# A change to a kernel

A Trainium2 kernel in raw Bass. Each change is traced through the code before it is run; then its result is given, and at the end why.

## The inputs

From the reference program:

~~~python
kernel_name = 'mk_metaformer_d2_conv_nhwc128_r2_41f5a6'
~~~

The reference program's inputs, by name, type and shape:

~~~text
x: float32 [1, 256, 256, 64]
L0_conv_mask: float32 [1, 256, 256]
L0_conv_ln_in_w: float32 [64]
L0_conv_ln_in_b: float32 [64]
L0_conv_w_ap: float32 [64, 64]
L0_conv_b_ap: float32 [64]
L0_conv_w_ag: float32 [64, 64]
L0_conv_b_ag: float32 [64]
L0_conv_w_bp: float32 [64, 64]
L0_conv_b_bp: float32 [64]
L0_conv_w_bg: float32 [64, 64]
L0_conv_b_bg: float32 [64]
L0_conv_ln_out_w: float32 [64]
L0_conv_ln_out_b: float32 [64]
L0_conv_w_z: float32 [64, 64]
L0_conv_b_z: float32 [64]
L0_conv_w_g: float32 [64, 64]
L0_conv_b_g: float32 [64]
L0_ffn_W: float32 [64, 64]
L0_ffn_V: float32 [64, 64]
L0_ffn_gamma: float32 [64]
L0_ffn_beta: float32 [64]
L1_conv_mask: float32 [1, 256, 256]
L1_conv_w_ap: float32 [64, 64]
L1_conv_b_ap: float32 [64]
L1_conv_w_ag: float32 [64, 64]
L1_conv_b_ag: float32 [64]
L1_conv_w_bp: float32 [64, 64]
L1_conv_b_bp: float32 [64]
L1_conv_w_bg: float32 [64, 64]
L1_conv_b_bg: float32 [64]
L1_conv_w_g: float32 [64, 64]
L1_conv_b_g: float32 [64]
L1_conv_w_z: float32 [64, 64]
L1_conv_b_z: float32 [64]
L1_conv_ln_in_w: float32 [64]
L1_conv_ln_in_b: float32 [64]
L1_conv_ln_out_w: float32 [64]
L1_conv_ln_out_b: float32 [64]
L1_ffn_router_w: float32 [64, 8]
L1_ffn_router_b: float32 [8]
L1_ffn_expert_w: float32 [8, 64, 64]
L1_ffn_expert_b: float32 [8, 64]
~~~

## The kernel

This version passes the check below. Parts that the changes do not touch are left out, as marked.

~~~python
from contextlib import ExitStack
import numpy as np
import concourse.bass as bass
from concourse import mybir
F32 = mybir.dt.float32
BF16 = mybir.dt.bfloat16
I32 = mybir.dt.int32
ALU = mybir.AluOpType
ACT = mybir.ActivationFunctionType
AX = mybir.AxisListType
P = 128
N = 256
C = 64
H = 2
R = 4
G = N // R
BLK = 32
NB = N // BLK
RB = NB // H
CH = 2
YROWS = 2 * R
YB = N // YROWS
E = 8
class Scope(ExitStack):
# ... lines 25 to 27 left out
    def sb(self, name, shape, dt=F32):
        return self.enter_context(self.nc.sbuf_tensor(f"{self.tag}_{name}", shape, dt))
    def ps(self, name, shape=(P, 512), dt=F32):
        return self.enter_context(self.nc.psum_tensor(f"{self.tag}_{name}", list(shape), dt))
    def sem(self, name):
        self.sems.append(self.nc.alloc_semaphore(f"{self.tag}_{name}"))
        return self.sems[-1]
# ... lines 35 to 39 left out
def over(ap, n):
    return ap.unsqueeze(len(ap.shape)).to_broadcast(list(ap.shape) + [n])
def constants(nc, ident, ones3, numbers):
    with Scope(nc, "cst") as m:
        made, rows_made = m.sem("made"), m.sem("rows_made")
        with nc.Block() as block:
            @block.vector
            def _(dve):
                dve.memset(ones3[:], 0.0).then_inc(rows_made, 1)
                dve.wait_ge(rows_made, 1)
                for q in range(3):
                    dve.memset(ones3[32 * q:32 * q + 1, :], 1.0).then_inc(rows_made, 1)
            @block.gpsimd
            def _(pool):
                pool.memset(ident[:], 0.0).then_inc(made, 1)
                pool.memset(numbers[:, 0:1], -0.5).then_inc(made, 1)
                pool.memset(numbers[:, 1:2], 1.0).then_inc(made, 1)
                pool.memset(numbers[:, 2:3], 1.5).then_inc(made, 1)
                pool.wait_ge(made, 4)
                pool.affine_select(out=ident[:], in_=ident[:], compare_op=ALU.not_equal, fill=1.0, base=0,
                                   pattern=[[-1, P]], channel_multiplier=1).then_inc(made, 1)
def center_weights(nc, tag, weights, ident, banks, biases=None):
    with Scope(nc, tag) as m:
        center = m.sb("center", [P, P])
        deal = m.sb("deal", [P, P]) if biases else None
        pc = banks
        step, centered = m.sem("step"), m.sem("centered")
        cuts = [(w, bias, at, min(at + 512, w.shape[1])) for w, bias in zip(weights, biases or weights)
                for at in range(0, w.shape[1], 512)]
        with nc.Block() as block:
            @block.vector
            def _(dve):
                if biases:
                    dve.memset(deal[:], 0.0)
                dve.memset(center[:], 0.0).then_inc(step, 1)
                dve.wait_ge(step, 1)
                for h in range(H):
                    if biases:
                        dve.memset(deal[32 * h:32 * h + 1, h * C:(h + 1) * C], 1.0 / C)
                    ins = dve.memset(center[h * C:(h + 1) * C, h * C:(h + 1) * C], -1.0 / C)
                ins.then_inc(step, 1)
                dve.wait_ge(step, 2)
                dve.tensor_tensor(center[:], center[:], ident[:], ALU.add).then_inc(step, 1)
                for n, (w, bias, a, b) in enumerate(cuts):
                    dve.wait_ge(centered, n + 1)
                    dve.tensor_copy(w[:, a:b], pc[n % 2][:, 0:b - a]).then_inc(step, 1)
            @block.tensor
            def _(pe):
                for n, (w, bias, a, b) in enumerate(cuts):
                    pe.wait_ge(step, 3 + max(n - 1, 0))
                    ins = pe.matmul(pc[n % 2][:, 0:b - a], center[:], w[:, a:b], start=True, stop=not biases)
# ... lines 91 to 167 stand in the diff
    scale, eps = kind
    stats = [m.sb(f"ln_stats{q}", [P, tiles // 2, 2, 3]) for q in range(2)]
    var = [m.sb(f"ln_var{q}", [P, tiles]) for q in range(2)]
    rstd = [m.sb(f"ln_rstd{q}", [P, tiles]) for q in range(2)]
    counted, var_made, known, scaled = (m.sem(n) for n in ("ln_counted", "ln_var_made", "ln_known", "ln_scaled"))
    def take_stats(dve, q, pairs, first):
        for k, pair in enumerate(pairs):
            ins = dve.bn_stats(stats[q][:, first + k].rearrange("p t s -> p (t s)"), pair.rearrange("p t c -> p c t"))
        if first + len(pairs) == tiles // 2:
            ins.then_inc(counted, 1)
    def finish_variances(dve, n, q):
        dve.wait_ge(counted, n + 1)
        dve.tensor_scalar(var[q][:].rearrange("p (k t) -> p k t", t=2), stats[q][:, :, :, 2], scale / C, eps,
                          ALU.mult, ALU.add).then_inc(var_made, 1)
    def find_variances(dve, n, q, pairs):
        take_stats(dve, q, pairs, 0)
        finish_variances(dve, n, q)
    def find_scales(pool, n, q):
        pool.wait_ge(var_made, n + 1)
        pool.tensor_tensor(rstd[q][:], var[q][:], numbers[:, 0:1].to_broadcast([P, tiles]), ALU.pow
                           ).then_inc(scaled if shifts else known, 1)
        if shifts:
            pool.wait_ge(scaled, n + 1)
            pool.tensor_tensor(shifts[q][:].rearrange("p (k t) -> p k t", t=2), stats[q][:, :, :, 1],
                               rstd[q][:].rearrange("p (k t) -> p k t", t=2), ALU.mult).then_inc(known, 1)
# ... lines 193 to 201 left out
        self.turn, self.base, self.looped, self.body = turn, base, looped, body
# ... lines 203 to 216 left out
def unit_steps(eng, step, first, last, head, tail, body=8):
# ... lines 218 to 225 left out
def fold_weights(nc, tag, packed, cols, weight, bank):
    with Scope(nc, tag) as m:
        pack = m.sb("pack", [P, P + 2 + cols])
        fold = m.sb("fold", [P, P])
        loaded, made, folded = m.sem("loaded"), m.sem("made"), m.sem("folded")
        with nc.Block() as block:
            @block.sync
            def _(sp):
                sp.dma_start(pack[:], packed).then_inc(loaded, 16)
            @block.vector
            def _(dve):
                dve.wait_ge(loaded, 16)
                dve.tensor_scalar(fold[:], pack[:, 0:P], pack[:, P:P + 1], pack[:, P + 1:P + 2], ALU.mult, ALU.add
                                  ).then_inc(made, 1)
                dve.wait_ge(folded, 1)
                dve.tensor_scalar(weight, bank[:, 0:cols], 1.0 / C, None, ALU.mult).then_inc(made, 1)
            @block.tensor
            def _(pe):
                pe.wait_ge(made, 1)
                pe.matmul(bank[:, 0:cols], fold[:], pack[:, P + 2:], start=True, stop=True).then_inc(folded, 1)
MAGIC = 0x5f3759df - (1 << 22) - (1 << 31)
def conv_project(nc, tag, x, mask, packed, a_res, b_dram, gate_dram, ident, numbers, parts=None):
    KINDS = 5
    COLS = KINDS * C
    HALF = P // 2
    CHUNKS = C // CH
    PIECES = 4
    PIECE = CHUNKS // PIECES
    PER = BLK // R
    B_STORED = 16 * H * PIECES
    T = H * R
    SCALE, EPS = DOUBLE
    with Scope(nc, tag) as m:
        weight = m.sb("weight", [P, COLS])
        tp = m.ps("tp")
# ... lines 261 to 268 left out
        stats = [m.sb(f"stats{q}", [P, 4, T, 3]) for q in range(2)]
        half_var = [m.sb(f"half_var{q}", [P, 4, T]) for q in range(2)]
        shifted = m.sb("shifted", [P, 4 * T], I32)
        guess = m.sb("guess", [P, 4 * T], I32)
        root = m.sb("root", [P, 4, T])
        rstd = [m.sb(f"rstd{q}", [P, 4, T]) for q in range(2)]
# ... lines 275 to 278 left out
        x_in = [m.sem(f"x_in{q}") for q in range(8)]
# ... lines 280 to 282 left out
        y_in, y_turned, summed = m.sem("y_in"), m.sem("y_turned"), m.sem("summed")
        counted, guessed, refined, scaled = (m.sem(n) for n in ("counted", "guessed", "refined", "scaled"))
        xn_act, xn_pool, xt_made, zt_made = (m.sem(n) for n in ("xn_act", "xn_pool", "xt_made", "zt_made"))
        v_made, sig_made, prod_made, masked, seen = (
            m.sem(n) for n in ("v_made", "sig_made", "prod_made", "masked", "seen"))
        REFINES = 14
        FIRST, LAST = -10, G + 4
# ... lines 290 to 294 left out
        def slot(u, i):
            return (u.n * R + i) % 3
        with nc.Block() as block:
# ... lines 298 to 478 left out
            def _(act):
                def normalise(u, part):
# ... lines 481 to 487 left out
                    for i in range(part * R // 2, (part + 1) * R // 2):
                        ins = act.activation(xn[u.mod(2)][:, i, 0, :], xs[u.mod(8)][:, 0, i, :], ACT.Identity,
                                             scale=rstd[q][:, k, i * H:i * H + 1], bias=lift[q][:, k, i * H:i * H + 1])
# ... lines 491 to 519 left out
            def _(pe):
                def turn_y(u):
# ... lines 522 to 525 left out
                    if (u - 1).real:
                        pe.wait_ge(summed, u.n)
# ... lines 528 to 530 left out
                def flip(u):
# ... lines 532 to 541 left out
                def project(u, i):
                    if not u.real:
                        return
                    if i == 0:
                        pe.wait_ge(zt_made, u.n + 1)
                        pe.sem_inc(seen, 1)
                    row = u.n * R + i
                    if row >= 3:
                        pe.wait_ge(prod_made, row - 2)
                        pe.sem_inc(seen, 1)
                    for h in range(H):
                        half = slice(h * HALF, (h + 1) * HALF)
                        pe.matmul(pv[slot(u, i)][:, h, 0:COLS], zt[u.mod(2)][half, i * P:(i + 1) * P], weight[half, :],
                                  start=True, stop=True).then_inc(v_made, 1)
                def step(s):
                    project(s, 0)
                    turn_y(s + 8)
                    project(s, 1)
                    flip(s + 1)
# ... lines 561 to 754 stand in the diff
        average = m.sb("average", [P, P])
        gamma_col, beta_col = m.sb("gamma", [P, 1]), m.sb("beta", [P, 1])
        xs = [m.sb(f"x{q}", [P, H, R, C]) for q in range(4)]
        xn = [m.sb(f"xn{q}", [P, R, H, C]) for q in range(2)]
        zt = [m.sb(f"zt{q}", [P, R * P]) for q in range(2)]
        find_variances, find_scales, rstd, known, (take_stats, finish_variances) = layer_norm(m, H * R, PLAIN, numbers)
        batch = m.sb("batch", [P, G, 6])
        moments = m.sb("moments", [P, 2])
        means, diff, var = m.sb("means", [P, 1]), m.sb("diff", [P, 1]), m.sb("var", [P, 1])
        inv = m.sb("inv", [P, 1])
        tp = [m.ps(f"tp{q}") for q in range(2)]
        po = [m.ps(f"po{q}") for q in range(2)]
        pm = m.ps("pm")
        pm2 = m.ps("pm2")
        x_in = [m.sem(f"x_in{q}") for q in range(4)]
        w_in, zeroed, w_made = m.sem("w_in"), m.sem("zeroed"), m.sem("w_made")
        xn_made, xt_made, zt_made, o_made, wx_made, counted = (
            m.sem(n) for n in ("xn_made", "xt_made", "zt_made", "o_made", "wx_made", "counted"))
        end = m.sem("end")
        inv_made = m.sem("inv_made")
        averaged = m.sem("averaged")
        with nc.Block() as block:
            @block.sync
            def _(sp):
                sp.wait_ge(zeroed, 1)
                for h in range(H):
                    sp.dma_start(weight[h * C:(h + 1) * C, h * C:(h + 1) * C], w_t).then_inc(w_in, 16)
                    sp.dma_start(gamma_col[h * C:(h + 1) * C, :], gamma.unsqueeze(1)).then_inc(w_in, 16)
                    sp.dma_start(beta_col[h * C:(h + 1) * C, :], beta.unsqueeze(1)).then_inc(w_in, 16)
                sp.wait_ge(w_in, 16 * 3 * H)
            @block.vector
            def _(dve):
                dve.memset(weight[:], 0.0).then_inc(zeroed, 1)
        center_weights(nc, tag + "c", [weight[:]], ident, po)
        with nc.Block() as block:
            @block.sync
            def _(sp):
                sp.sem_inc(xn_made, 4)
                with sp.Fori(0, G // 4) as t:
                    for j in range(4):
                        n = t * 4 + j
                        sp.wait_ge(xn_made, n + 1)
                        sp.dma_start(xs[j][:], x[:, :, bass.ds(n * R, R), :]).then_inc(x_in[j], 16)
            @block.vector
            def _(dve):
                at = 0
                for a in range(H):
                    for b in range(H):
                        cols = average[:, a * C:(a + 1) * C]
# ... lines 804 to 810 left out
                def measure(n, t, j):
                    dve.wait_ge(x_in[j], 16 * (t + 1))
                    take_stats(dve, j % 2, [xs[j][:, h, i:i + 2, :] for h in range(H) for i in range(0, R, 2)], 0)
# ... lines 814 to 818 left out
                def count(u):
# ... lines 820 to 855 left out
            def _(pool):
                find_scales(pool, 0, 0)
                find_scales(pool, 1, 1)
                find_scales(pool, 2, 0)
                def unit(u, t, j, ahead):
                    if ahead > 2:
                        find_scales(pool, u + 3, (j + 3) % 2)
                quads(pool, unit)
                pool.wait_ge(end, 2 * H + 6)
                pool.tensor_tensor(inv[:], inv[:], numbers[:, 0:1], ALU.pow).then_inc(inv_made, 1)
            @block.tensor
            def _(pe):
                def flip(n, q):
                    pe.wait_ge(xn_made, n + 5)
                    for i in range(R):
                        ins = pe.transpose(tp[q][:, i * P:(i + 1) * P], xn[q][:, i].rearrange("p h c -> p (h c)"),
                                           ident[:])
                    ins.then_inc(xt_made, 1)
# ... lines 874 to 902 left out
def scan(nc, tag, v_t, wx, scale, shift, y_dram):
    STEPS = 64
    SH = P // STEPS
    CHUNKS = N * H * SH
    WARM = 16
    NY = 8
# ... lines 909 to 921 left out
        pc = m.ps("count")
        v_in, zeroed, started, product, summed, y_made, ends_made, check, counted, again_made = (
            m.sem(n) for n in ("v_in", "zeroed", "started", "product", "summed", "y_made", "ends_made", "check",
                               "counted", "again_made"))
        seen = m.sem("seen")
        CHECKS = 5
        stored = [m.sem(f"stored{q}") for q in range(2)]
# ... lines 929 to 940 left out
        def sweeps(eng, run, sets_flag=False):
# ... lines 942 to 1063 left out
def experts(nc, tag, x, packed, selector, out, ident, numbers):
    T = H * R
    EP = E // 2
    F16 = mybir.dt.float16
    HALF = P // 2
    with Scope(nc, tag) as m:
        pack = m.sb("pack", list(packed.shape))
        cut = {}
        at = 0
        for name, width in EXPERT_PACK:
# ... lines 1074 to 1079 left out
        rest = [m.sb(f"rest{q}", [P, H, R, C]) for q in range(4)]
# ... lines 1081 to 1085 left out
        stats = [m.sb(f"stats{q}", [P, T, 3]) for q in range(2)]
        var = [m.sb(f"var{q}", [P, T]) for q in range(2)]
        rstd = [m.sb(f"rstd{q}", [P, T]) for q in range(2)]
# ... lines 1089 to 1091 left out
        below = m.sb("below", [P, T4, E])
        first = m.sb("first", [P, T4, E])
# ... lines 1094 to 1102 left out
        tp = m.ps("tp")
        rt = m.ps("routing")
        po = m.ps("po")
        tb = m.ps("tb")
        pb = [m.ps(f"spread{q}") for q in range(4)]
        loaded, folded, weights_made = (m.sem(n) for n in ("loaded", "folded", "weights_made"))
        with nc.Block() as block:
            @block.sync
            def _(sp):
                sp.dma_start(pack[:], packed).then_inc(loaded, 16)
                sp.dma_start(select[:].rearrange("p h e c -> p (h e c)"), selector).then_inc(loaded, 16)
            @block.tensor
            def _(pe):
                pe.wait_ge(loaded, 32)
                pe.matmul(pb[0][:, 0:EP * C], cut["center"], cut["expert"], start=True, stop=False)
                pe.matmul(pb[0][:, 0:EP * C], cut["deal"], cut["expert_bias"], start=False, stop=True)
                pe.matmul(pb[1][:, 0:H * E], cut["center"], cut["router"], start=True, stop=False)
                pe.matmul(pb[1][:, 0:H * E], cut["deal"], cut["router_bias"], start=False, stop=True
                          ).then_inc(folded, 1)
            @block.vector
            def _(dve):
                dve.wait_ge(folded, 1)
                dve.tensor_copy(expert[:].rearrange("p e c -> p (e c)"), pb[0][:, 0:EP * C]).then_inc(weights_made, 1)
                dve.tensor_copy(router[:], pb[1][:, 0:H * E]).then_inc(weights_made, 1)
        x_in = [m.sem(f"x_in{q}") for q in range(4)]
        rest_in = [m.sem(f"rest_in{q}") for q in range(4)]
        stored = [m.sem(f"stored{q}") for q in range(4)]
        doubled = [m.sem(f"doubled{q}") for q in range(8)]
        counted, var_made, scaled, multiplied, known, xn_made, xt_made, zt_made, l_made, l_copied = (
            m.sem(n) for n in ("counted", "var_made", "scaled", "multiplied", "known", "xn_made", "xt_made", "zt_made", "l_made", "l_copied"))
# ... lines 1133 to 1136 left out
        e_made, y_copied, y_turned, out_made, seen = (
            m.sem(n) for n in ("e_made", "y_copied", "y_turned", "out_made", "seen"))
        RANK_STEPS, WEIGH_STEPS = 8, 6
        DVE_BLOCKS = 8
        FIRST, LAST, HEAD, TAIL = -12, G + 1, 14, 16
# ... lines 1142 to 1147 left out
        with nc.Block() as block:
# ... lines 1149 to 1389 left out
                def store(u):
                    if not u.real:
                        return
                    act.wait_ge(out_made, u.n + 1)
                    act.dma_start(out[:, :, row_block(u), :], rest[u.mod(4)][:]).then_inc(stored[u.mod(4)], 16)
# ... lines 1395 to 1409 left out
            def _(pe):
# ... lines 1411 to 1441 left out
                def spread_out(u, p):
# ... lines 1443 to 1450 left out
                    rows = wt16[(u.base // 4) % 2][:, u.mod(4) * P:(u.mod(4) + 1) * P]
# ... lines 1452 to 1497 left out
EXPERT_PACK = [("center", P), ("deal", P), ("expert", E // 2 * C), ("router", H * E), ("expert_bias", E // 2 * C),
               ("router_bias", H * E), ("rank", E), ("lower", 1), ("far", 1)]
def pack_experts(router_w, router_b, expert_w, expert_b):
    eye = np.eye(H, dtype=np.float32)
    ones = np.ones((C, C), np.float32)
    part = {
# ... lines 1504 to 1518 left out
    packed = np.concatenate([part[name] for name, _ in EXPERT_PACK], 1)
    row = np.arange(P)
    pick_h, pick_e = row % 16 // E, row % E
    h, e, half = np.arange(H)[:, None, None], 2 * np.arange(E // 2)[None, :, None], (np.arange(P) // C)[None, None, :]
    selector = (pick_h[:, None, None, None] == h) & (pick_e[:, None, None, None] == e + half)
    return packed, selector.reshape(P, -1).astype(np.float16)
def pack_conv(w):
    names = ("ag", "bg", "g", "ap", "bp")
    packed = np.zeros((P, P + 2 + 5 * C), np.float32)
    packed[0:C, 0:P] = np.tile(C * np.eye(C, dtype=np.float32) - 1.0, (1, 2))
    packed[0:C, P] = w["ln_in_w"]
    packed[0:C, P + 1] = w["ln_in_b"]
    packed[C, P + 1] = 1.0
# ... lines 1532 to 1539 stand in the diff
    b_dram = scratch("b_scratch", [H, C // CH, P, H, RB, BLK, CH])
    gate_dram = scratch("gate_scratch", [P, H, N, C])
    t0 = scratch("after_conv0", [P, H, N, C])
    y_dram = scratch("scan_scratch", [P, YB, P, YROWS])
    t1 = scratch("after_scan", [P, H, N, C])
    t2 = scratch("after_conv1", [P, H, N, C])
    with ExitStack() as s:
        ident = s.enter_context(nc.sbuf_tensor("ident", [P, P], F32))
        ones3 = s.enter_context(nc.sbuf_tensor("ones3", [P, P], BF16))
# ... lines 1549 to 1559 stand in the diff
                    scan_input(nc, "si", t0, a["L0_ffn_W_t"], a["L0_ffn_gamma"], a["L0_ffn_beta"], wx, scale, shift,
                               ident, numbers)
                    scan(nc, "sc", a["L0_ffn_V_t"], wx, scale, shift, y_dram)
        experts(nc, "ex", t2, a["expert_pack"], a["expert_select"], out, ident, numbers)
def kernel(**inputs):
    import concourse.bacc as bacc
    from concourse.bass_utils import run_bass_kernel_spmd
    arrays = {}
    for name, value in inputs.items():
        v = np.asarray(value)
        if name == "x":
            v = v.reshape(N, H, P, C).transpose(2, 1, 0, 3)
        elif name.endswith("_mask"):
# ... lines 1573 to 1581 stand in the diff
    nc = bacc.Bacc("TRN2", target_bir_lowering=False, num_devices=1)
    aps = {k: nc.dram_tensor("in_" + k, v.shape, mybir.dt.from_np(v.dtype), kind="ExternalInput").ap()
           for k, v in arrays.items()}
    out = nc.dram_tensor("out_0", (P, H, N, C), F32, kind="ExternalOutput").ap()
    build(nc, aps, out)
    r = run_bass_kernel_spmd(nc, [{"in_" + k: v for k, v in arrays.items()}], core_ids=[0])
    return r.results[0]["out_0"].transpose(2, 1, 0, 3).reshape(1, N, N, C)
~~~

## The check

Each version is built for the chip and then run in the instruction-level simulator with its race detector on. The run must end, and the outputs must be finite and agree with the reference within bounds. A version can fail by a data race, a semaphore race, a deadlock, NaN or inf, wrong values, a read of memory that it has not written, or a refusal by the build. The simulator fills memory that was never written with NaN and refuses most reads of bytes that still belong to an earlier tile.

## Change 1, to the kernel above

~~~diff
--- before.py
+++ after.py
@@ -91,77 +91,6 @@
                     if biases:
                         ins = pe.matmul(pc[n % 2][:, 0:b - a], deal[:], bias[:, a:b], start=False, stop=True)
                     ins.then_inc(centered, 1)
-def prepare_weights(nc, tag, weight, bias3, blocks, gain, offset, ident):
-    width = len(blocks) * H * C
-    with Scope(nc, tag) as m:
-        gain_col = m.sb("gain_col", [P, 1])
-        offset_col = m.sb("offset_col", [P, 1])
-        offset_rows = m.sb("offset_rows", [P, P])
-        bias_rows = m.sb("bias_rows", [P, width])
-        part = [m.sb(f"part{q}", [P, width], BF16) for q in range(3 if bias3 is not None else 0)]
-        folded = [m.ps(f"folded{q}") for q in range(2)]
-        zeroed, loaded, rows, summed, step = (m.sem(n) for n in ("zeroed", "loaded", "rows", "summed", "step"))
-        n_loads = len(blocks) * (H + 1) + 2 * H
-        cuts = [(at, min(at + 512, width)) for at in range(0, width, 512)]
-        with nc.Block() as block:
-            @block.sync
-            def _(sp):
-                sp.wait_ge(zeroed, 3)
-                for k, (matrix, bias) in enumerate(blocks):
-                    for h in range(H):
-                        at = (k * H + h) * C
-                        sp.dma_start(weight[h * C:(h + 1) * C, at:at + C], matrix).then_inc(loaded, 16)
-                    at = k * H * C
-                    sp.dma_start(bias_rows[0:65:32, at:at + H * C].rearrange("q (h c) -> q h c", h=H),
-                                 bias.unsqueeze(0).unsqueeze(0).to_broadcast([3, H, C])).then_inc(loaded, 16)
-                for h in range(H):
-                    sp.dma_start(gain_col[h * C:(h + 1) * C, :], gain.unsqueeze(1)).then_inc(loaded, 16)
-                    sp.dma_start(offset_col[h * C:(h + 1) * C, :], offset.unsqueeze(1)).then_inc(loaded, 16)
-            @block.tensor
-            def _(pe):
-                pe.wait_ge(rows, 1)
-                for q, (a, b) in enumerate(cuts):
-                    pe.matmul(folded[q][:, 0:b - a], offset_rows[:], weight[:, a:b],
-                              start=True, stop=True).then_inc(summed, 1)
-            @block.vector
-            def _(dve):
-                dve.memset(weight[:], 0.0).then_inc(zeroed, 1)
-                dve.memset(bias_rows[:], 0.0).then_inc(zeroed, 1)
-                dve.memset(offset_rows[:], 0.0).then_inc(zeroed, 1)
-                if bias3 is not None:
-                    dve.memset(bias3[:], 0.0).then_inc(step, 1)
-                dve.wait_ge(loaded, 16 * n_loads)
-                dve.wait_ge(zeroed, 3)
-                for q in range(3):
-                    ins = dve.tensor_copy(offset_rows[:, 32 * q:32 * q + 1], offset_col[:])
-                ins.then_inc(rows, 1)
-                dve.wait_ge(summed, len(cuts))
-                for q, (a, b) in enumerate(cuts):
-                    ins = dve.tensor_tensor(bias_rows[:, a:b], bias_rows[:, a:b], folded[q][:, 0:b - a], ALU.add)
-                ins.then_inc(step, 1)
-                dve.tensor_scalar(weight[:], weight[:], gain_col[:], None, ALU.mult).then_inc(step, 1)
-                if bias3 is None:
-                    dve.wait_ge(step, 2)
-                    columns = bias_rows[:].rearrange("p (k h c) -> p k h c", h=H, c=C)
-                    for h in range(H):
-                        dve.memset(columns[32 * h:32 * h + 1, :, 1 - h, :], 0.0)
-                    return
-                at = 3
-                dve.wait_ge(step, at)
-                for q in range(3):
-                    dve.tensor_copy(part[q][:], bias_rows[:]).then_inc(step, 1)
-                    at += 1
-                    dve.wait_ge(step, at)
-                    if q < 2:
-                        dve.tensor_tensor(bias_rows[:], bias_rows[:], part[q][:], ALU.subtract).then_inc(step, 1)
-                        at += 1
-                        dve.wait_ge(step, at)
-                cols = bias3.shape[1]
-                for q in range(3):
-                    ins = dve.tensor_copy(bias3[32 * q:32 * q + 32, :], part[q][32 * q:32 * q + 32, 0:cols])
-                ins.then_inc(step, 1)
-        center_weights(nc, tag + "c", [weight[:]], ident, folded,
-                       [bias_rows[:]] if bias3 is None else None)
 PLAIN = (1.0, 1e-5)
 DOUBLE = (1.0 + 1e-5, 1e-11)
 def layer_norm(m, tiles, kind, numbers, shifts=None):
@@ -561,194 +490,286 @@
                     project(s, 2)
                     project(s, 3)
                 run(pe, step)
-def conv_combine(nc, tag, x, w, a_res, b_dram, gate_dram, out, ident, ones3, numbers):
-    TI = P
-    TILES = [(h, ih) for h in range(H) for ih in range(N // TI)]
-    STEPS = 16
-    SR = TI // STEPS
-    SC = C // STEPS
-    SUBS = SC // CH
-    BUFS = 3
-    TURN = 2 * BUFS
+def newton(pool, numbers, guess, half_var, root, rstd, done, base):
+    three_halves = numbers[:, 2:3].to_broadcast(list(rstd.shape))
+    for k in range(3):
+        was = guess if k == 0 else rstd
+        for j, (out, a, b, op) in enumerate([(root, was, was, ALU.mult), (root, root, half_var, ALU.mult),
+                                             (root, root, three_halves, ALU.subtract), (rstd, was, root, ALU.mult)]):
+            if j or k:
+                pool.wait_ge(done, base + 4 * k + j)
+            pool.tensor_tensor(out, a, b, op).then_inc(done, 1)
+def conv_combine(nc, tag, x, packed, a_res, b_dram, gate_dram, out, ident, ones3, numbers):
+    CHUNKS = C // CH
+    SR = 8
+    STEPS = N // SR
     PAIRS = SR // 2
-    ROUNDS = len(TILES) + 1
-    last_step = len(TILES) * STEPS - 1
+    QUAD = 4 * SR
+    LAST = H * STEPS
+    ROOTS = 12
+    LEAD = 6
+    SAFE = STEPS - 4
     rows = [t.rearrange("p h i c -> p (h i) c") for t in (x, gate_dram, out)]
     with Scope(nc, tag) as m:
         weight = m.sb("weight", [P, H * C])
         bias3 = m.sb("bias3", [P, C], BF16)
-        prepare_weights(nc, tag + "p", weight, bias3, [(w["w_z"], w["b_z"])], w["ln_out_w"], w["ln_out_b"], ident)
-        ptile = [m.sb(f"p{q}", [P, TI, C]) for q in range(2)]
-        bch = [m.sb(f"bch{q}", [P, H, P, CH]) for q in range(BUFS)]
-        gs = [m.sb(f"g{q}", [P, SR, C]) for q in range(2)]
-        pn = m.sb("pn", [P, SR, C])
-        pt = m.sb("pt", [P, PAIRS * P])
-        find_variances, find_scales, rstd, known, _ = layer_norm(m, SR, PLAIN, numbers)
-        psum = [m.ps(f"sum{q}") for q in range(2)]
+        po = [m.ps(f"po{q}") for q in range(2)]
+        fold_projection(nc, tag + "w", packed, weight, bias3, po)
+        ptile = m.sb("p", [P, N, C])
+        room = [m.sb(f"room{q}", [P, 512]) for q in range(6)]
+        stats = m.sb("stats", [P, 4, SR, 3])
+        half_var = m.sb("half_var", [P, QUAD])
+        shifted = m.sb("shifted", [P, QUAD], I32)
+        guess = m.sb("guess", [P, QUAD], I32)
+        root = m.sb("root", [P, QUAD])
+        rstd = [m.sb(f"rstd{q}", [P, 4, SR]) for q in range(2)]
+        psum = [m.ps(f"sum{q}") for q in range(3)]
         tp = [m.ps(f"tp{q}") for q in range(2)]
-        po = [m.ps(f"po{q}") for q in range(2)]
-        b_in = [m.sem(f"b_in{j}") for j in range(BUFS)]
+        gs = room[4:6]
+        b_in = [m.sem(f"b_in{q}") for q in range(6)]
+        x_in = [m.sem(f"x_in{q}") for q in range(4)]
+        g_in = [m.sem(f"g_in{q}") for q in range(2)]
         chunk_used, p_made = m.sem("chunk_used"), m.sem("p_made")
-        x_in = [m.sem(f"x_in{q}") for q in range(2)]
-        g_in = [m.sem(f"g_in{q}") for q in range(2)]
-        pn_made, pt_made, pt_copied, o_made, gated, added, stored = (
-            m.sem(n) for n in ("pn_made", "pt_made", "pt_copied", "o_made", "gated", "added", "stored"))
-        def rounds(eng, body):
-            for r in range(ROUNDS):
-                for q in range(2):
-                    body(r, 0, q, q == 0, False, (0, (r * STEPS + q) * SUBS))
-                with eng.Fori(0, (STEPS - 4) // TURN) as turn:
-                    for k in range(TURN):
-                        body(r, turn * BUFS + (1 + k // 2), k % 2, False, False, (turn, (r * STEPS + 2 + k) * SUBS))
-                for q in range(2):
-                    body(r, STEPS // 2 - 1, q, False, q == 1, (0, ((r + 1) * STEPS - 2 + q) * SUBS))
-        def chunk(at, j):
-            turn, number = at
-            return (number + j) % BUFS, turn * (TURN * SUBS // BUFS) + (number + j) // BUFS
-        def now(part, r, t, q):
-            if r > 0:
-                half = t + (r - 1) * (STEPS // 2)
-                part(half * 2 + q, half, q, r - 1)
-        def behind(part, r, t, q, first):
-            if r > 0 and not (r == 1 and first):
-                half = t + (r - 1) * (STEPS // 2) - (1 - q)
-                part(half * 2 + 1 - q, half, 1 - q, r - 2 if first else r - 1)
-        def before(part, r, t, q, last):
-            if r == 1 and isinstance(t, int) and t == 0 and q == 0:
-                part(0, 0, 0, 0)
-            if r > 0 and not (r == ROUNDS - 1 and last):
-                half = t + (r - 1) * (STEPS // 2) + q
-                part(half * 2 + 1 - q, half, 1 - q, r if last else r - 1)
-        def at_end(part):
-            part(last_step, last_step // 2, 1, len(TILES) - 1)
-        def slot(n, tile, i=None):
-            at = (n - tile * STEPS) * SR
-            return bass.ds(at, SR) if i is None else bass.ds(at + i, 2)
+        counted, guessed, refined = m.sem("counted"), m.sem("guessed"), m.sem("refined")
+        pn_made, flipped, pt_copied, o_made, gated, added = (
+            m.sem(n) for n in ("pn_made", "flipped", "pt_copied", "o_made", "gated", "added"))
+        stored_early, stored_late, stored, seen = (
+            m.sem(n) for n in ("stored_early", "stored_late", "stored", "seen"))
+        def buffer(k):
+            if k < CHUNKS:
+                return k % 6, k // 6, k - 6
+            t = k - CHUNKS
+            q = t % 2
+            first_half = len(range(q, CHUNKS, 6))
+            return q, first_half + t // 2, k - 2 if t >= 2 else max(range(q, CHUNKS, 6))
+        def pn(n):
+            return room[2 if n < STEPS or n % 2 == 0 else 0][:].rearrange("p (i c) -> p i c", c=C)
+        def pt(n):
+            return room[3 if n < STEPS or n % 2 == 0 else 1]
+        def spare(n):
+            return 1 if n <= STEPS else 2
+        def p_rows(n, i, count):
+            at = n % STEPS * SR + i
+            if n < STEPS:
+                return ptile[:, at:at + count, :]
+            return a_res[:, 0, :, at:at + count].rearrange("p c i -> p i c")
+        def x_rows(n):
+            return ptile[:, n % STEPS * SR:(n % STEPS + 1) * SR, :]
         with nc.Block() as block:
             @block.sync
             def _(sp):
-                sp.sem_inc(chunk_used, BUFS)
-                def body(r, t, q, first, last, at):
-                    if r < len(TILES):
-                        for j in range(SUBS):
-                            s = t * 2 + q
-                            buf, _ = chunk(at, j)
-                            sp.wait_ge(chunk_used, (s + r * STEPS) * SUBS + j + 1)
-                            sp.dma_start(bch[buf][:].rearrange("p k j c -> p (k j c)"),
-                                         b_dram[TILES[r][0], bass.ds(s * SUBS + j, 1)]
-                                         .rearrange("n p k b j c -> p (n k b j c)")).then_inc(b_in[buf], 16)
-                rounds(sp, body)
+                def load_b(k):
+                    q, _, last = buffer(k)
+                    if last >= 0:
+                        sp.wait_ge(chunk_used, last + 1)
+                    sp.dma_start(room[q][:], b_dram[k // CHUNKS, k % CHUNKS].rearrange("p k b j c -> p (k b j c)")
+                                 ).then_inc(b_in[q], 16)
+                def load_x(n):
+                    if n < STEPS:
+                        sp.wait_ge(pn_made, n + 1)
+                    elif n % STEPS < SAFE:
+                        sp.wait_ge(stored_early, 16 * SAFE)
+                    else:
+                        sp.wait_ge(stored_late, 16 * (STEPS - SAFE))
+                    if n >= 4:
+                        sp.sem_inc(seen, 1)
+                        sp.wait_ge(added, n - 3)
+                        sp.sem_inc(seen, 1)
+                    sp.dma_start(x_rows(n), rows[0][:, n * SR:(n + 1) * SR, :]).then_inc(x_in[n % 4], 16)
+                for k in range(CHUNKS + 2):
+                    load_b(k)
+                for n in range(STEPS):
+                    load_x(n)
+                    if n + 2 < CHUNKS:
+                        load_b(CHUNKS + n + 2)
+                for n in range(STEPS, LAST):
+                    load_x(n)
             @block.tensor
             def _(pe):
-                pe.sem_inc(pt_made, 1)
-                def add_up(r, s, q, chunks):
-                    _, ih = TILES[r]
-                    n = s + r * STEPS
-                    pe.wait_ge(p_made, n + 1)
-                    for j in range(SUBS):
-                        buf, before_it = chunk(chunks, j)
-                        pe.wait_ge(b_in[buf], (before_it + 1) * 16)
-                        for c in range(CH):
-                            at = (j * CH + c) * TI
-                            for k in range(H):
-                                ins = pe.matmul(psum[q][:, at:at + TI], bch[buf][:, k, :, c],
-                                                a_res[:, k, bass.ds(s * SC + j * CH + c, 1), ih * TI:(ih + 1) * TI],
-                                                start=k == 0, stop=k == H - 1)
-                        ins.then_inc(chunk_used, 1)
-                def flip(n, half, q, tile):
+                def add_up(k):
+                    q, before_it, _ = buffer(k)
+                    b = room[q][:].rearrange("p (k j c) -> p k j c", k=H, c=CH)
+                    pe.wait_ge(b_in[q], (before_it + 1) * 16)
+                    if k >= 3:
+                        pe.wait_ge(p_made, k - 2)
+                    for c in range(CH):
+                        for half in range(H):
+                            ins = pe.matmul(psum[k % 3][:, c * N:(c + 1) * N], b[:, half, :, c],
+                                            a_res[:, half, k % CHUNKS * CH + c, :], start=half == 0, stop=half == H - 1)
+                    ins.then_inc(chunk_used, 1)
+                def flip(n):
                     pe.wait_ge(pn_made, n + 1)
+                    if n >= 2:
+                        pe.wait_ge(pt_copied, n - 1)
                     for j in range(PAIRS):
-                        ins = pe.transpose(tp[q][:, j * P:(j + 1) * P],
-                                           pn[:, 2 * j:2 * j + 2, :].rearrange("p i c -> p (i c)"), ident[:])
-                    ins.then_inc(pt_made, 1)
-                def project(n, half, q, tile):
+                        ins = pe.transpose(tp[n % 2][:, j * P:(j + 1) * P],
+                                           pn(n)[:, 2 * j:2 * j + 2, :].rearrange("p i c -> p (i c)"), ident[:])
+                    ins.then_inc(flipped, 1)
+                def project(n):
                     pe.wait_ge(pt_copied, n + 1)
-                    pe.wait_ge(gated, n + 1)
-                    pe.matmul(po[q][:], ones3[:], bias3[:].unsqueeze(1).to_broadcast([P, SR, C]),
+                    if n >= 2:
+                        pe.wait_ge(gated, n - 1)
+                    pe.matmul(po[n % 2][:], ones3[:], bias3[:].unsqueeze(1).to_broadcast([P, SR, C]),
                               start=True, stop=True)
                     for j in range(PAIRS):
-                        ins = pe.matmul(po[q][:, j * 2 * C:(j + 1) * 2 * C], pt[:, j * P:(j + 1) * P], weight[:],
+                        ins = pe.matmul(po[n % 2][:, j * 2 * C:(j + 1) * 2 * C], pt(n)[:, j * P:(j + 1) * P], weight[:],
                                         start=False, stop=True, skip_group_check=True)
                     ins.then_inc(o_made, 1)
-                def body(r, t, q, first, last, at):
-                    if r < len(TILES):
-                        add_up(r, t * 2 + q, q, at)
-                    behind(project, r, t, q, first)
-                    now(flip, r, t, q)
-                rounds(pe, body)
-                at_end(project)
+                for k in range(CHUNKS):
+                    add_up(k)
+                for n in range(STEPS):
+                    add_up(CHUNKS + n)
+                    if n:
+                        project(n - 1)
+                    flip(n)
+                project(STEPS - 1)
+                for n in range(STEPS, LAST):
+                    flip(n)
+                    if n > STEPS:
+                        project(n - 1)
+                project(LAST - 1)
             @block.vector
             def _(dve):
-                dve.sem_inc(gated, 2)
-                def measure(n, half, q, tile):
-                    dve.wait_ge(p_made, (tile + 1) * STEPS + 2)
-                    find_variances(dve, n, q, [ptile[tile % 2][:, slot(n, tile, i), :] for i in range(0, SR, 2)])
-                def scale(n, half, q, tile):
-                    dve.wait_ge(known, n + 1)
-                    dve.wait_ge(pt_made, n + 1)
-                    dve.tensor_tensor(pn[:], ptile[tile % 2][:, slot(n, tile), :], over(rstd[q][:], C),
-                                      ALU.mult).then_inc(pn_made, 1)
-                def gate(n, half, q, tile):
+                def measure(n):
+                    dve.wait_ge(p_made, CHUNKS if n < STEPS else 2 * CHUNKS)
+                    if n % 4 == 0 and n:
+                        dve.wait_ge(guessed, n // 4 * 3 - 2)
+                    for i in range(0, SR, 2):
+                        ins = dve.bn_stats(stats[:, n % 4, i:i + 2, :].rearrange("p t s -> p (t s)"),
+                                           p_rows(n, i, 2).rearrange("p t c -> p c t"))
+                    ins.then_inc(counted, 1)
+                    if n % 4 == 3:
+                        first_guess(n // 4)
+                def first_guess(quad):
+                    dve.wait_ge(counted, quad * 4 + 4)
+                    if quad:
+                        dve.wait_ge(refined, quad * ROOTS)
+                    dve.tensor_scalar(half_var[:], stats[:, :, :, 2].rearrange("p n i -> p (n i)"), 0.5 / C, 0.5e-5,
+                                      ALU.mult, ALU.add).then_inc(guessed, 1)
+                    dve.wait_ge(guessed, quad * 3 + 1)
+                    dve.tensor_scalar(shifted[:], half_var[:].bitcast(I32), 1, None, ALU.logical_shift_right
+                                      ).then_inc(guessed, 1)
+                    dve.wait_ge(guessed, quad * 3 + 2)
+                    dve.tensor_scalar(guess[:], shifted[:], -1, MAGIC, ALU.mult, ALU.add).then_inc(guessed, 1)
+                def scale(n):
+                    dve.wait_ge(refined, (n // 4 + 1) * ROOTS)
+                    if n:
+                        dve.wait_ge(flipped, n + 1 - spare(n))
+                    else:
+                        dve.wait_ge(chunk_used, CHUNKS)
+                    dve.tensor_tensor(pn(n), p_rows(n, 0, SR), over(rstd[n // 4 % 2][:, n % 4, :], C), ALU.mult
+                                      ).then_inc(pn_made, 1)
+                def gate(n):
                     dve.wait_ge(o_made, n + 1)
-                    dve.wait_ge(g_in[q], (half + 1) * 16)
-                    flat = gs[q][:].rearrange("p i c -> p (i c)")
-                    dve.tensor_tensor(flat, po[q][:], flat, ALU.mult).then_inc(gated, 1)
-                def body(r, t, q, first, last, at):
-                    before(measure, r, t, q, last)
-                    now(scale, r, t, q)
-                    behind(gate, r, t, q, first)
-                rounds(dve, body)
-                at_end(gate)
+                    dve.wait_ge(g_in[n % 2], (n // 2 + 1) * 16)
+                    dve.tensor_tensor(gs[n % 2][:], po[n % 2][:], gs[n % 2][:], ALU.mult).then_inc(gated, 1)
+                for half in range(H):
+                    for n in range(half * STEPS, half * STEPS + LEAD):
+                        measure(n)
+                    for n in range(half * STEPS, (half + 1) * STEPS):
+                        scale(n)
+                        if n + LEAD < (half + 1) * STEPS:
+                            measure(n + LEAD)
+                        if n % STEPS:
+                            gate(n - 1)
+                    gate(n)
             @block.gpsimd
             def _(pool):
-                def rescaling(n, half, q, tile):
-                    find_scales(pool, n, q)
-                def add(n, half, q, tile):
-                    pool.wait_ge(gated, n + 3)
-                    pool.wait_ge(x_in[q], (half + 1) * 16)
-                    at = ptile[tile % 2][:, slot(n, tile), :]
-                    pool.tensor_tensor(at, at, gs[q][:], ALU.add).then_inc(added, 1)
-                def body(r, t, q, first, last, at):
-                    before(rescaling, r, t, q, last)
-                    behind(add, r, t, q, first)
-                rounds(pool, body)
-                at_end(add)
+                def refine(quad):
+                    pool.wait_ge(guessed, quad * 3 + 3)
+                    if quad >= 2:
+                        pool.wait_ge(pn_made, (quad - 1) * 4)
+                    newton(pool, numbers, guess[:].bitcast(F32), half_var[:], root[:],
+                           rstd[quad % 2][:].rearrange("p n i -> p (n i)"), refined, quad * ROOTS)
+                def add(n):
+                    pool.wait_ge(gated, n + 1)
+                    pool.wait_ge(x_in[n % 4], (n // 4 + 1) * 16)
+                    pool.tensor_tensor(x_rows(n), x_rows(n), gs[n % 2][:].rearrange("p (i c) -> p i c", c=C), ALU.add
+                                       ).then_inc(added, 1)
+                for half in range(H):
+                    refine(half * STEPS // 4)
+                    for n in range(half * STEPS, (half + 1) * STEPS):
+                        if n % 4 == 2 and n + 4 < (half + 1) * STEPS:
+                            refine(n // 4 + 1)
+                        if n % STEPS:
+                            add(n - 1)
+                    add(n)
             @block.scalar
             def _(act):
-                act.sem_inc(p_made, 2)
-                def fetch_gate(n, q):
-                    act.dma_start(gs[q][:], rows[1][:, bass.ds(n * SR, SR), :]).then_inc(g_in[q], 16)
-                fetch_gate(0, 0)
-                fetch_gate(1, 1)
-                def take_sums(r, s, q):
-                    n = s + r * STEPS
-                    act.wait_ge(chunk_used, (n + 1) * SUBS + BUFS)
-                    act.activation(ptile[r % 2][:, :, bass.ds(s * SC, SC)].rearrange("p i c -> p c i"),
-                                   psum[q][:].rearrange("p (c i) -> p c i", c=SC), ACT.Copy).then_inc(p_made, 1)
-                def take_flipped(n, half, q, tile):
-                    act.wait_ge(pt_made, n + 2)
-                    act.activation(pt[:], tp[q][:], ACT.Copy).then_inc(pt_copied, 1)
-                    act.dma_start(ptile[tile % 2][:, slot(n, tile), :],
-                                  rows[0][:, bass.ds(n * SR, SR), :]).then_inc(x_in[q], 16)
-                def store(n, half, q, tile):
+                def take_sums(k):
+                    act.wait_ge(chunk_used, k + 1)
+                    c0 = k % CHUNKS * CH
+                    to = ptile[:, :, c0:c0 + CH].rearrange("p i c -> p c i") if k < CHUNKS else a_res[:, 0, c0:c0 + CH, :]
+                    act.activation(to, psum[k % 3][:].rearrange("p (c i) -> p c i", c=CH), ACT.Copy).then_inc(p_made, 1)
+                def fetch_gate(n):
+                    if n >= LAST:
+                        return
+                    act.dma_start(gs[n % 2][:].rearrange("p (i c) -> p i c", c=C), rows[1][:, n * SR:(n + 1) * SR, :]
+                                  ).then_inc(g_in[n % 2], 16)
+                def take_flipped(n):
+                    act.wait_ge(flipped, n + 1)
+                    if n:
+                        act.wait_ge(o_made, n + 1 - spare(n))
+                    act.activation(pt(n)[:], tp[n % 2][:], ACT.Copy).then_inc(pt_copied, 1)
+                def store(n):
                     act.wait_ge(added, n + 1)
-                    act.dma_start(rows[2][:, bass.ds(n * SR, SR), :],
-                                  ptile[tile % 2][:, slot(n, tile), :]).then_inc(stored, 16)
-                    if not isinstance(n, int) or n + 2 <= last_step:
-                        fetch_gate(n + 2, q)
-                def body(r, t, q, first, last, at):
-                    if first:
-                        behind(store, r, t, q, first)
-                        if 2 <= r < len(TILES):
-                            act.wait_ge(stored, 16 * STEPS * (r - 1))
-                    if r < len(TILES):
-                        take_sums(r, t * 2 + q, q)
-                    now(take_flipped, r, t, q)
-                    if not first:
-                        behind(store, r, t, q, first)
-                rounds(act, body)
-                at_end(store)
-                act.wait_ge(stored, 16 * (last_step + 1))
+                    act.dma_start(rows[2][:, n * SR:(n + 1) * SR, :], x_rows(n)).then_inc(
+                        stored_early if n < SAFE else stored_late if n < STEPS else stored, 16)
+                    fetch_gate(n + 2)
+                for k in range(CHUNKS):
+                    take_sums(k)
+                fetch_gate(0)
+                fetch_gate(1)
+                for n in range(STEPS):
+                    take_sums(CHUNKS + n)
+                    take_flipped(n)
+                    if n:
+                        store(n - 1)
+                for n in range(STEPS, LAST):
+                    store(n - 1) if n == STEPS else None
+                    take_flipped(n)
+                    if n > STEPS:
+                        store(n - 1)
+                store(LAST - 1)
+                act.wait_ge(stored, 16 * STEPS)
+def fold_projection(nc, tag, packed, weight, bias3, banks):
+    with Scope(nc, tag) as m:
+        pack = m.sb("pack", [P, 2 * P + 2 + C])
+        fold = m.sb("fold", [P, P])
+        offset = m.sb("offset", [P, P])
+        rest = [m.sb(f"rest{q}", [P, C]) for q in range(2)]
+        part = [m.sb(f"part{q}", [P, C], BF16) for q in range(3)]
+        loaded, made, folded = m.sem("loaded"), m.sem("made"), m.sem("folded")
+        center, matrix, below = pack[:, 0:P], pack[:, P:2 * P], pack[:, 2 * P + 2:]
+        with nc.Block() as block:
+            @block.sync
+            def _(sp):
+                sp.dma_start(pack[:], packed).then_inc(loaded, 16)
+            @block.tensor
+            def _(pe):
+                pe.wait_ge(made, 2)
+                pe.matmul(banks[0][:, 0:P], fold[:], matrix, start=True, stop=True).then_inc(folded, 1)
+                pe.matmul(banks[1][:, 0:C], offset[:], below, start=True, stop=True).then_inc(folded, 1)
+            @block.vector
+            def _(dve):
+                dve.wait_ge(loaded, 16)
+                dve.tensor_scalar(fold[:], center, pack[:, 2 * P:2 * P + 1], None, ALU.mult).then_inc(made, 1)
+                dve.tensor_copy(offset[:], pack[:, 2 * P + 1:2 * P + 2].to_broadcast([P, P])).then_inc(made, 1)
+                dve.wait_ge(folded, 2)
+                dve.tensor_scalar(weight[:], banks[0][:, 0:P], 1.0 / C, None, ALU.mult).then_inc(made, 1)
+                was = banks[1][:, 0:C]
+                for q in range(3):
+                    dve.tensor_copy(part[q][:], was).then_inc(made, 1)
+                    dve.wait_ge(made, 4 + 2 * q)
+                    if q < 2:
+                        dve.tensor_tensor(rest[q][:], was, part[q][:], ALU.subtract).then_inc(made, 1)
+                        dve.wait_ge(made, 5 + 2 * q)
+                        was = rest[q][:]
+                dve.memset(bias3[:], 0.0).then_inc(made, 1)
+                dve.wait_ge(made, 9)
+                for q in range(3):
+                    ins = dve.tensor_copy(bias3[32 * q:32 * q + 32, :], part[q][32 * q:32 * q + 32, :])
+                ins.then_inc(made, 1)
 def scan_input(nc, tag, x, w_t, gamma, beta, wx, scale, shift, ident, numbers):
     with Scope(nc, tag) as m:
         weight = m.sb("weight", [P, P])
@@ -1532,8 +1553,19 @@
     packed[0:C, P + 2:] = np.concatenate([w["w_" + k] for k in names], 1)
     packed[C, P + 2:] = np.concatenate([w["b_" + k] for k in names])
     return packed
+def pack_projection(w):
+    packed = np.zeros((P, 2 * P + 2 + C), np.float32)
+    packed[:, 0:P] = np.kron(np.eye(2, dtype=np.float32), C * np.eye(C, dtype=np.float32) - 1.0)
+    packed[0:C, P:P + C] = w["w_z"]
+    packed[C:P, P + C:2 * P] = w["w_z"]
+    packed[:, 2 * P] = np.tile(w["ln_out_w"], 2)
+    packed[0:C, 2 * P + 1] = w["ln_out_b"]
+    packed[C, 2 * P + 1] = 1.0
+    packed[0:C, 2 * P + 2:] = w["w_z"]
+    packed[C, 2 * P + 2:] = w["b_z"]
+    return packed
 CONV_IN = ["ln_in_w", "ln_in_b", "w_ap", "b_ap", "w_ag", "b_ag", "w_bp", "b_bp", "w_bg", "b_bg", "w_g", "b_g"]
-CONV = ["ln_out_w", "ln_out_b", "w_z", "b_z"]
+CONV_OUT = ["ln_out_w", "ln_out_b", "w_z", "b_z"]
 def build(nc, a, out):
     def scratch(name, shape):
         return nc.dram_tensor(name, shape, F32, kind="Internal").ap()
@@ -1549,11 +1581,10 @@
         numbers = s.enter_context(nc.sbuf_tensor("numbers", [P, 3], F32))
         constants(nc, ident, ones3, numbers)
         for layer, (x, y, parts) in enumerate([(a["x"], t0, None), (t1, t2, (t0, y_dram))]):
-            w = {k: a[f"L{layer}_conv_{k}"] for k in CONV}
             with nc.sbuf_tensor(f"a_res{layer}", [P, H, C, N], F32) as a_res:
                 conv_project(nc, f"cp{layer}", x, a[f"L{layer}_conv_mask"], a[f"L{layer}_conv_pack"], a_res, b_dram, gate_dram, ident,
                              numbers, parts)
-                conv_combine(nc, f"cc{layer}", x, w, a_res, b_dram, gate_dram, y, ident, ones3, numbers)
+                conv_combine(nc, f"cc{layer}", x, a[f"L{layer}_conv_pack_out"], a_res, b_dram, gate_dram, y, ident, ones3, numbers)
             if layer == 0:
                 with nc.sbuf_tensor("wx", [P, P, N], F32) as wx, nc.sbuf_tensor("bn_scale", [P, 1], F32) as scale, \
                         nc.sbuf_tensor("bn_shift", [P, 1], F32) as shift:
@@ -1573,9 +1604,10 @@
             v = v.reshape(N, H, P).transpose(2, 1, 0)
         elif name in ("L0_ffn_W", "L0_ffn_V"):
             name, v = name + "_t", v.T
-        if not name.startswith("L1_ffn") and name[8:] not in CONV_IN:
+        if not name.startswith("L1_ffn") and name[8:] not in CONV_IN + CONV_OUT:
             arrays[name] = np.ascontiguousarray(v)
     for layer in ("L0_conv_", "L1_conv_"):
+        arrays[layer + "pack_out"] = pack_projection({k: np.asarray(inputs[layer + k]) for k in CONV_OUT})
         arrays[layer + "pack"] = pack_conv({k: np.asarray(inputs[layer + k]) for k in CONV_IN})
     arrays["expert_pack"], arrays["expert_select"] = pack_experts(
         *(np.asarray(inputs["L1_ffn_" + k]) for k in ("router_w", "router_b", "expert_w", "expert_b")))
~~~

### Trace

1. Hunks in order.
- `prepare_weights` is removed, with its semaphores, two banks and its call to `center_weights`.
- `newton` is added: a Pool chain of 12 ops per quad on `done`.
- `conv_combine` is rewritten: one `ptile` [P,256,64], six `room` buffers of 512 fp32 shared by B chunks, `pn`, `pt` and `gs`, banks `po`×2, `psum`×3, `tp`×2, static loops with STEPS=32, LAST=64, and second-half sums written over `a_res[:, 0]`.
- `fold_projection` is added: `pack` [P,322], semaphores `loaded`, `made`, `folded`, writing `weight` and `bias3`.
- `pack_projection`, `CONV_OUT`, the call in `build` and the host filter in `kernel` change.

2. Space. The old body held 65536 bytes of `ptile`, 6144 of `bch`, 4096 of `gs`, 2048 of `pn`, 2048 of `pt`. The new one holds 65536 + 12288, plus `stats` 384, four 128-byte tiles and `rstd` 256: 78976 against 79872 plus statistics. It is smaller. With `a_res` 131072, `weight`, `bias3`, `ident`, `ones3` and `numbers` the total is 211468, under the about 208 KiB that the Trainium skill's SBUF page leaves on trn2. The fold scope exits before `ptile` is allocated. PSUM uses 2+3+2 = 7 of 8 banks.

3. `fold_projection` counts. `made`: fold 1, offset 2 (PE waits 2), weight 3, part0 4 (wait 4), rest0 5 (wait 5), part1 6, rest1 7, part2 8, memset 9 (wait 9), copies 10. Formula `4 + 2 * q` gives 4, 6, 8 and `5 + 2 * q` gives 5, 7; all agree. DVE reads both banks after `folded` 2. The first subtract has one PSUM input, which is allowed.

4. Fold values. out[m,c] = Σk (C·δ−1)·gain[k]·W[k,c]; times 1/C this is gain·W minus its column mean, so the mean removal is folded in and `pn` may be uncentred. `matrix` is block-diagonal `w_z`, matching the pairs that `flip` transposes. The bias row is Σ ln_b·W + b_z, equal on all partitions; parts go to partitions 0–31, 32–63, 64–95 and `ones3` picks rows 0, 32, 64. Rows 96–127 are zeroed by `dve.memset(bias3[:], 0.0)`.

5. Rooms and B loads. k=0..31 uses k%6 with `last` k−6. k=32 gives q=0, count 6, last 30 (range(0,32,6) ends at 30); k=33 gives q=1, count 6, last 31; k=34 gives q=0, count 7, last 32. Each load waits `chunk_used` ≥ last+1, so a `b_in` semaphore never has two DMAs in flight, and the PE waits (count+1)*16. Closed.

6. Are rooms 2–5 free when reused? `scale(0)` writes room 2 after `dve.wait_ge(chunk_used, CHUNKS)`. `fetch_gate(0)` follows `take_sums(31)`, which waited `chunk_used` 32; `pt(0)` in room 3 also comes later on the same queue. Rooms 0 and 1 become pn(33), pt(33): DVE has passed `p_made` 64, and ACT has passed `chunk_used` 64. Closed.

7. Sums. `psum[k % 3]` is rewritten after `p_made` k−2, which is `take_sums(k-3)`. The two c groups share a bank but the first is complete when the second's start clears bits. Does overwriting `a_res[:, 0, c0:c0+CH, :]` lose an operand? Only chunks k−32 and k read those channels, and `act.wait_ge(chunk_used, k + 1)` follows the second. DVE reads them after `p_made` 64.

8. `pn`/`pt`/`tp`/`po` reuse. n=1: flipped ≥1. n=32: spare 1, flipped ≥32. n=33: room 0, flipped ≥32. n=34: room 2 again, flipped ≥33, so flip(32) is done. `take_flipped` mirrors this on `o_made`. `flip` waits `pt_copied` n−1 and `project` waits `gated` n−1, each the user two steps back of the same bank.

9. Statistics. measure(4) overwrites stats slot 0 after guessed ≥1, the half_var op of quad 0. measure(32) waits 22 = 21+1. `first_guess(1)` waits refined 12 before rewriting `half_var`. `rstd[quad % 2]` waits pn_made (quad−1)*4. `newton` adds 12, with waits base+1..base+11, equal to ROOTS. Refines run at n=2..26 for quads 1..7, then 8, then 34..58 for 9..15.

10. Is the sign right? MAGIC minus 2^31 sets the sign bit, so the guess is −y. Each round computes y(½v·y²−1.5), flipping the sign; three rounds end positive. The 2^22 term compensates for the halved variance, and 0.5e-5 is half of PLAIN's eps. fp32 rounding of the integer guess costs about a hundred units of its last place, which Newton removes.

11. x and stores. `load_x(n)` for n<32 overwrites rows after `pn_made` n+1, so both bn_stats and scale are past. From n=4, `added` n−3 shows `x_in[n%4]` was consumed. n=32..59 waits all 28 early stores, n=60..63 all 4 late ones; full totals, so mixed DMA completions cannot fake them. ACT ends with `stored` 512. `fetch_gate(n+2)` follows `added` n+1, so `gs` is free.

12. Deadlock, middle trip n=10. SP: load_x(10) needs scale(10) → flip(9) → add_up(41), loaded after load_x(7). It also needs added 7 → gate(6) → project(6), before flip(7). PE add_up(42) needs the load after load_x(8) and take_sums(39), both earlier. ACT: take_flipped(10) needs project(9), before flip(10) on PE; store(9) needs add(9) → gate(9), which follows scale(10) and measure(16). measure(16) needs guessed 10, from measure(15) after scale(9). Pool refine(3) at n=10 needs guessed 12, also from measure(15), and comes before add(9). No loop.

13. Start and seam. scale(0) needs refine(0), from measure(3). At the seam, project(31), gate(31), add(31) and store(31) all precede flip(32)'s consumers; store(31) runs before take_flipped(32). load_x(32) needs store(27), long issued. n=33: scale(33) → flip(33) → project(32) → gate(32) → add(32); pt_copied 33 comes from take_flipped(32), before it. Last: project(63), gate(63), add(63), store(63). No cycle.

14. Host. `CONV_OUT` entries are filtered and reappear inside `pack_out`, width 322 = 2P+2+C, matching `pack`. No printed line still calls `prepare_weights`. `layer_norm` stays for `scan_input`.

15. Weighing: no fault found. The riskiest new access is the overwriting of `a_res[:, 0]`, closed by `act.wait_ge(chunk_used, k + 1)`; next is the room reuse, closed in step 6. The forecast is a pass, the remaining doubt lying in left-out helper lines.

Verdict before the run: it passes the check (chance of passing: 88 in 100).

### Result

The version passed the check. It also gave the right result on a Trainium2 chip.

## Why change 1 passed

A near version read memory that it had not written, or went out of bounds:

~~~text
RuntimeError: Attempt to read data for sbuf tensor cc0_bias3 (id: 41) accessed memory that's potentially conflicting with
  - cp0_weight (line 29, 
~~~

From that version to this one:

~~~diff
--- before.py
+++ after.py
@@ -766,4 +766,6 @@
                         dve.wait_ge(made, 5 + 2 * q)
                         was = rest[q][:]
+                dve.memset(bias3[:], 0.0).then_inc(made, 1)
+                dve.wait_ge(made, 9)
                 for q in range(3):
                     ins = dve.tensor_copy(bias3[32 * q:32 * q + 32, :], part[q][32 * q:32 * q + 32, :])
~~~

The easiest place to break is the bias matmul in `project`: `pe.matmul(po[n % 2][:], ones3[:], bias3[:].unsqueeze(1).to_broadcast([P, SR, C]), ...)`. It reads `bias3` on all 128 partitions. The closing loop of `fold_projection`, `bias3[32 * q:32 * q + 32, :]` for q = 0, 1, 2, writes only partitions 0 to 95. `dve.memset(bias3[:], 0.0).then_inc(made, 1)` supplies partitions 96 to 127. `dve.wait_ge(made, 9)` orders it before the copies that overwrite the rest: eight increments precede the memset, so 9 means it is complete.

The near version lacks exactly those two lines. Its message names a read of `cc0_bias3` meeting bytes of `cp0_weight`, an earlier kernel part's tensor. Likely the refused read is this matmul, since it is the only printed use of `bias3` after the fold. The zero rows of `ones3` do not excuse the read: the operand still covers those partitions.

The deciding rule comes from the check's text and the message: most reads of bytes that still belong to an earlier tile are refused. On a chip the stale bytes would be multiplied by zero, harmless unless they hold a NaN or inf pattern; not run.

The other risks close in the code too: `act.wait_ge(chunk_used, k + 1)` guards the overwrite of `a_res[:, 0]`, and the `last` value from `buffer` guards room reuse among the B loads.

The trace in hindsight. The forecast was right. Step 4 decided the point that the near version exposes: it saw that the parts fill only partitions 0–31, 32–63 and 64–95, and that rows 96–127 are zeroed by the memset; step 3 had counted that memset as `made` 9. The recounts hold: 78976 and 211468 bytes, `pack` width 322, room counts 6, 6 and 7, `guessed` 22 for `measure(32)`, 12 increments per `newton` call, and the n=10 chain. Step 15 ranked the `a_res[:, 0]` overwrite as riskiest, while the near version failed at `bias3`. The pass settles its doubt about left-out lines for this run; the chip result was also right.

To carry over. When a rewritten setup fills a matmul operand by partition groups, compare the partitions written with those the matmul reads; rows that meet zeros in the other operand still need a write, ordered before any overlapping copies.
